# A change to a kernel

A Trainium2 kernel in raw Bass. Each change is traced through the code before it is run; then its result is given, and at the end why.

## The inputs

From the reference program:

~~~python
kernel_name = 'mk_decoder_preln_d1_seqx_r4_b651c7'
~~~

The reference program's inputs, by name, type and shape:

~~~text
x: float32 [8, 256, 256]
ctx_1024: float32 [8, 256, 256]
L0_attn_Wq: float32 [256, 256]
L0_attn_bq: float32 [256]
L0_attn_Wk: float32 [256, 256]
L0_attn_bk: float32 [256]
L0_attn_Wv: float32 [256, 256]
L0_attn_bv: float32 [256]
L0_attn_Wo: float32 [256, 256]
L0_attn_bo: float32 [256]
L0_xattn_wq_w: float32 [256, 256]
L0_xattn_wq_b: float32 [256]
L0_xattn_wk_w: float32 [256, 256]
L0_xattn_wk_b: float32 [256]
L0_xattn_wv_w: float32 [256, 256]
L0_xattn_wv_b: float32 [256]
L0_xattn_wc_w: float32 [256, 256]
L0_xattn_wc_b: float32 [256]
L0_ffn_Wr: float32 [256, 8]
L0_ffn_br: float32 [8]
L0_ffn_W1: float32 [8, 256, 1024]
L0_ffn_b1: float32 [8, 1024]
L0_ffn_W2: float32 [8, 1024, 256]
L0_ffn_b2: float32 [8, 256]
~~~

## The kernel

This version passes the check below. Parts that the changes do not touch are left out, as marked.

~~~python
from contextlib import ExitStack
import numpy as np
import concourse.bass as bass
from concourse import mybir
F32 = mybir.dt.float32
F16 = mybir.dt.float16
I32 = mybir.dt.int32
U32 = mybir.dt.uint32
ALU = mybir.AluOpType
ACT = mybir.ActivationFunctionType
AX = mybir.AxisListType
P = 128
BATCH, SEQ, D = 8, 256, 256
H, DH = 16, 16
KD = D // P
# ... lines 16 to 28 left out
SCALE = float(DH) ** -0.5
# ... lines 30 to 49 left out
    before = np.concatenate([e[None, :] < e[:, None], e[None, :] <= e[:, None]])
# ... lines 51 to 64 left out
def build(nc, x, ctxT, w_qkv, b_qkv, w_o, b_o, wx_q, wx_k, wx_v, wx_c, bx_q, bx_k, bx_v, bx_c,
          wr, br, w1, b1, w2, b2, cos, sin, cumsum_m, ident, rank_m, route_c, spare_x, spare_rows, rows, out):
    with ExitStack() as ctx:
# ... lines 68 to 70 left out
        def sem(name):
            return ctx.enter_context(nc.semaphore(name))
# ... lines 73 to 98 left out
        XC = 4 * P
        NC = TOKENS // XC
# ... lines 101 to 105 left out
        kv = sb("kv", [P, NC, KD, XC])
        weights_in = [*staged, *(kv[:, c].rearrange("p k s -> p (k s)") for c in range(2))]
# ... lines 108 to 138 left out
        k_relu = [early[:, NC + 2 + i] for i in range(2)]
# ... lines 140 to 178 left out
        bounds_of = sb("bounds_of", [P, 2 * E, E])
        bounds = sb("bounds", [P, 2 * E])
        place_of = sb("place_of", [P, NT, E])
        oh_place = sb("oh_place", [P, TOP, NT, E])
        place = sb("place", [P, TOP * NT])
        place_i = sb("place_i", [P, TOP * NT], I32)
        block_i = sb("block_i", [P, TOP * NT], I32)
        block_f = sb("block_f", [P, TOP * NT])
        pos = sb("pos", [P, TOP * NT])
        gate_parts = sb("gate_parts", [P, 2, TOP * NT], F16)
        table = sb("table", [P, TOP * NT, 3, NB], F16)
        reached = sb("reached", [P, NB + 1, E])
        owner = sb("owner", [P, NB + 1])
        spare_ids = sb("spare_ids", [P, NB])
        pos_oh = [X[:, i * 4 * P:(i + 1) * 4 * P].bitcast(F16).rearrange("p (j q) -> p j q", q=P) for i in range(TOP * NT // 8)]
        routing.close()
        scope = late
        hid = [sb(f"hid{i}", [P, KF, P]) for i in range(2)]
        hid_hi = [sb(f"hid_hi{i}", [P, KF, P], F16) for i in range(2)]
        hid_lo = [sb(f"hid_lo{i}", [P, KF, P], F16) for i in range(2)]
        gated_b2 = [sb(f"gated_b2{i}", [P, D]) for i in range(2)]
        y = [sb(f"y{i}", [P, D]) for i in range(2)]
        late.close()
        scope = ctx
        sb("before_w2", [P, (NC + 3) * KD * XC + 3 * TC * D + TC * (E + 2 * 8)])
        W2 = sb("W2", [P, E, KF, 2, D], F16)
        w1_now = [X[:, i * KD * DFF:(i + 1) * KD * DFF].bitcast(F16).rearrange("p (k h n) -> p k h n", k=KD, h=2) for i in range(2)]
        def const(name):
            at_, n = RC_AT[name]
            return route_sb[:, at_:at_ + n]
        s1_ps = ctx.enter_context(nc.psum_tensor("s1_ps", [P, 512], F32))
        s2_ps = [ctx.enter_context(nc.psum_tensor(f"s2_ps{i}", [P, 512], F32)) for i in range(2)]
        o_ps = ctx.enter_context(nc.psum_tensor("o_ps", [P, 512], F32))
        s_ps = [ctx.enter_context(nc.psum_tensor(f"s_ps{i}", [P, 4, SEQ], F32)) for i in range(2)]
        s_halves = [s_ps[i][:, 2 * j:2 * j + 2, :].rearrange("p h s -> p (h s)") for i in range(2) for j in range(2)]
        key_ps = [s_halves[0:2], s_halves[2:4]]
        x_ps = [s1_ps[:, :], s2_ps[0][:, :], s2_ps[1][:, :], *s_halves]
        rank_ps = s2_ps[0][:, 0:(NT + 1) * E].rearrange("p (t e) -> p t e", e=E)
        table_ps = s2_ps[1][:, 0:3 * NB]
        xgT_ps = [bank[:, 0:D].bitcast(F16).rearrange("p (h k s) -> p h k s", h=2, k=KD) for bank in (s1_ps, o_ps)]
        hid_ps = [s_ps[i][:, :, :].rearrange("p h s -> p (h s)").rearrange("p (m s) -> p m s", s=P) for i in range(2)]
        y_ps = [bank[:, 0:D] for bank in s2_ps]
        x0_loaded = sem("x0_loaded")
        x_loaded = sem("x_loaded")
        wqkv_loaded = sem("wqkv_loaded")
        wo_loaded = sem("wo_loaded")
        cross_loaded = sem("cross_loaded")
        stacks_cleared = sem("stacks_cleared")
        consts_set = sem("consts_set")
        half_set = sem("half_set")
        keys_cleared = sem("keys_cleared")
        id16_ready = sem("id16_ready")
        ln_stats = sem("ln_stats")
        ln_mv = sem("ln_mv")
        var_ready = sem("var_ready")
        guess_ready = sem("guess_ready")
        newton_step = sem("newton_step")
        ln_rstd = sem("ln_rstd")
        xn_ready = sem("xn_ready")
        s1_done = sem("s1_done")
        s1_moved = sem("s1_moved")
        v_ready = sem("v_ready")
        s2_done = sem("s2_done")
        s2_moved = [sem(f"s2_moved{i}") for i in range(2)]
        rot_c_ready = sem("rot_c_ready")
        rot_s_ready = sem("rot_s_ready")
        roped_ready = sem("roped_ready")
        hi_ready = sem("hi_ready")
        lo_ready = sem("lo_ready")
        even_kT_moved = sem("even_kT_moved")
        negm_ready = sem("negm_ready")
        xb_ready = sem("xb_ready")
        scores_ready = sem("scores_ready")
        exp_done = sem("exp_done")
        pv_done = sem("pv_done")
        o_scaled = sem("o_scaled")
        oT_ready = sem("oT_ready")
        rsums_ready = sem("rsums_ready")
        o_moved = sem("o_moved")
        wo_done = sem("wo_done")
# ... lines 259 to 264 stand in the diff
        x_done = sem("x_done")
        x_moved = [sem(f"x_moved{i}") for i in range(len(x_ps))]
        keys_loaded = sem("keys_loaded")
        ctx_loaded = [sem(f"ctx_loaded{i}") for i in range(NC)]
        xc_ready = sem("xc_ready")
        xc_normed = sem("xc_normed")
        x3_normed = sem("x3_normed")
        k_heads_ready = sem("k_heads_ready")
        ratio_ready = sem("ratio_ready")
        q_heads_ready = sem("q_heads_ready")
        mixed_ready = sem("mixed_ready")
        x3_high = sem("x3_high")
        x3_low = sem("x3_low")
        rows_stored = sem("rows_stored")
        x_stored = sem("x_stored")
        spare_stored = sem("spare_stored")
        best_found = sem("best_found")
        best_kept = sem("best_kept")
        route_loaded = sem("route_loaded")
        b2_loaded = sem("b2_loaded")
        gap_ready = sem("gap_ready")
        gap_exp = sem("gap_exp")
        choices_ready = sem("choices_ready")
        ranks_done = sem("ranks_done")
        routed = sem("routed")
        gates_split = sem("gates_split")
        table_ready = sem("table_ready")
        high_gates = sem("high_gates")
        pos_ready = sem("pos_ready")
        table_done = sem("table_done")
        experts_ready = sem("experts_ready")
        ids_ready = sem("ids_ready")
        ids_copied = sem("ids_copied")
        xg_transposed = [sem(f"xg_transposed{i}") for i in range(2)]
        first_xg_transposed = sem("first_xg_transposed")
        xgT_moved = sem("xgT_moved")
        first_done = sem("first_done")
        gelu_done = sem("gelu_done")
        hi_split = sem("hi_split")
        lo_split = sem("lo_split")
        second_done = sem("second_done")
        gated_b2_ready = sem("gated_b2_ready")
        y_ready = sem("y_ready")
        added = sem("added")
        w1_copied = sem("w1_copied")
        gathered = [sem(f"gathered{i}") for i in range(2)]
        w_loaded = [sem(f"w_loaded{i}") for i in range(4)]
        w_scaled = sem("w_scaled")
        w_high = sem("w_high")
        w_low = sem("w_low")
        second_low_dve = sem("second_low_dve")
        X_ORDER = [("xT", 0, 0, 0), ("xT", 0, 1, 0), ("q", 0, 0, 0), ("q", 0, 1, 0), ("xT", 1, 0, 0), ("xT", 1, 1, 0),
                   ("q", 1, 0, 0), ("q", 1, 1, 0), ("xT", 2, 0, 1), ("xT", 2, 1, 2), ("wc", 0, 0, 0), ("wc", 0, 1, 1),
                   ("q", 2, 0, 2), ("q", 2, 1, 0), ("wc", 1, 0, 1), ("wc", 1, 1, 2), ("x3T", 0, 0, 0), ("x3T", 0, 1, 1),
                   ("xT", 3, 0, 3), ("xT", 3, 1, 4), ("logits", 0, 0, 5), ("q", 3, 0, 6), ("q", 3, 1, 2), ("wc", 2, 0, 0),
                   ("wc", 2, 1, 1), ("xT", 4, 0, 3), ("xT", 4, 1, 4), ("q", 4, 0, 5), ("q", 4, 1, 6), ("x3T", 1, 0, 2),
                   ("x3T", 1, 1, 0), ("wc", 3, 0, 1), ("logits", 1, 0, 3), ("wc", 4, 0, 4), ("x3T", 2, 0, 5),
                   ("x3T", 2, 1, 6), ("logits", 2, 0, 2), ("x3T", 3, 0, 0), ("x3T", 3, 1, 1), ("logits", 3, 0, 3),
                   ("x3T", 4, 0, 4), ("x3T", 4, 1, 5), ("logits", 4, 0, 6)]
        def x_use(what, c, part=0):
            n = [u[:3] for u in X_ORDER].index((what, c, part))
            bank = X_ORDER[n][3]
            return n, bank, sum(u[3] == bank for u in X_ORDER[:n])
        def x_arrived(eng, what, c, part=0):
            n, bank, _ = x_use(what, c, part)
            eng.wait_ge(x_done, n + 1)
            return x_ps[bank], x_moved[bank]
        def x_left(eng, what, c, part=0):
            _, bank, before = x_use(what, c, part)
            eng.wait_ge(x_moved[bank], before + 1)
        LN_ORDER = [(2, 0), (2, 1), (2, 2), (2, 3), (3, 0), (3, 1), (2, 4), (3, 2), (3, 3), (3, 4)]
        def ln_use(which, c):
            n = LN_ORDER.index((which, c))
            base, before = n % LN_SETS * 4, sum(PIECES[p][1] for _, p in LN_ORDER[:n])
            return n, before, slice(base, base + PIECES[c][1])
        def tiles_to(c):
            return sum(PIECES[c])
        def beside(c):
            n = PIECES[c][1]
            return slice(n, 2 * n) if c == NP - 1 else slice(0, n)
# ... lines 345 to 360 left out
        def mixture(c, m):
            first, n = PIECES[c]
            return kv[:, first // TC, m, first % TC * P:(first % TC + n) * P]
# ... lines 364 to 522 left out
        def _(pool):
            nc.gpsimd.memset(minus_half[:, :], -0.5).then_inc(half_set, 1)
            pool.wait_ge(half_set, 1)
            def inverse_deviation(n, stats_done, of):
# ... lines 527 to 530 left out
                nc.gpsimd.tensor_scalar(var_eps[:, c], mv[:, of, 1], EPS, None, ALU.add).then_inc(var_ready, 1)
# ... lines 532 to 534 left out
                nc.gpsimd.tensor_tensor(newton[:, 0, c], guess[:, c], guess[:, c], ALU.mult).then_inc(newton_step, 1)
                pool.wait_ge(newton_step, 3 * n + 1)
                nc.gpsimd.tensor_tensor(newton[:, 1, c], newton[:, 0, c], var_eps[:, c], ALU.mult).then_inc(newton_step, 1)
                pool.wait_ge(half_set, 1)
                pool.wait_ge(newton_step, halved)
                nc.gpsimd.tensor_scalar(newton[:, 2, c], newton[:, 1, c], -0.5, 1.5, ALU.mult, ALU.add).then_inc(newton_step, 1)
                pool.wait_ge(newton_step, 3 * n + 3)
                nc.gpsimd.tensor_tensor(rstd[:, of], guess[:, c], newton[:, 2, c], ALU.mult).then_inc(ln_rstd, 1)
            def values(b, o):
# ... lines 544 to 547 left out
                nc.gpsimd.tensor_tensor(v1[o][:, :, :, 0:DH], v_raw[:, :, :].rearrange("p t (h d) -> p t h d", d=DH),
                                        bqkv_sb[:, 2 * D:].rearrange("p (h d) -> p h d", d=DH).unsqueeze(1)
                                        .to_broadcast([P, T, H, DH]), ALU.add).then_inc(v_ready, 1)
# ... lines 551 to 557 left out
            def add_output_bias(b):
# ... lines 559 to 561 left out
                nc.gpsimd.tensor_tensor(rows, rows, bo_sb[:, :].unsqueeze(1).to_broadcast([P, T, D]),
                                        ALU.add).then_inc(xb_ready, 1)
            def rotate(b, t):
                pool.wait_ge(s1_moved, S1_USES * b + U_QK[t] + 1)
                nc.gpsimd.tensor_tensor(
                    rot_c[:, t, :].rearrange("p (h d) -> p h d", d=DH),
                    qk[:, t, :].rearrange("p (h d) -> p h d", d=DH),
                    cos_sb[:, t, :].unsqueeze(1).to_broadcast([P, 2 * H, DH]), ALU.mult).then_inc(rot_c_ready, 1)
                pool.wait_ge(rot_c_ready, T * b + t + 1)
                pool.wait_ge(rot_s_ready, T * b + t + 1)
                nc.gpsimd.tensor_tensor(roped[:, t, :], rot_c[:, t, :], rot_s[:, t, :], ALU.add).then_inc(roped_ready, 1)
# ... lines 573 to 581 left out
            def shift(b, o, t):
# ... lines 583 to 587 left out
                nc.gpsimd.tensor_scalar(q_stack[o][:, t, :, ROW_MAX], mx[:, t, :], -1.0, None,
                                        ALU.mult).then_inc(negm_ready, 1)
            def ratios(c):
                for m in range(KD):
                    pool.wait_ge(cum_moved, KD * c + m + 1)
                    nc.gpsimd.tensor_tensor(kv[:, c, m, :], k_exp[c % 2][:, m, :], kv[:, c, m, :],
                                            ALU.mult).then_inc(ratio_ready, 1)
# ... lines 595 to 597 left out
            def add_cross_bias(c):
                pool.wait_ge(cross_loaded, CROSS_LOADS)
                pool.wait_ge(xc_normed, tiles_to(c))
                nc.gpsimd.tensor_tensor(chunk_rows(c), chunk_rows(c), bxc_sb[:, :].unsqueeze(1).to_broadcast([P, PIECES[c][1], D]),
                                        ALU.add).then_inc(xc_ready, 1)
            def mix(c):
                for m in range(KD):
                    pool.wait_ge(q_heads_ready, KD * c + m + 1)
                    nc.gpsimd.tensor_tensor(mixture(c, m), q_exp[:, m, tokens_beside(c)], mixture(c, m),
                                            ALU.mult).then_inc(mixed_ready, 1)
# ... lines 608 to 714 left out
            def gate_b2(i, o):
# ... lines 716 to 719 left out
                nc.gpsimd.tensor_tensor(gated_b2[o][:, :].unsqueeze(1), b2_sb[:, bass.ds(e, 1), :],
                                        block_gates[:, bass.ds(i, 1)].unsqueeze(2).to_broadcast([P, 1, D]),
                                        ALU.mult).then_inc(gated_b2_ready, 1)
            def add(i, o, copies):
                nc.gpsimd.tensor_copy(add_ids[o][:, :], block_rows[:, bass.ds(i, 1)]).then_inc(ids_copied, 1)
                copied, have, before = at(pool, copies + 1), at(pool, i + 1), at(pool, 16 * i)
                pool.wait_ge(half_set, 1)
                pool.wait_ge(ids_copied, copied)
                pool.wait_ge(y_ready, have)
                pool.wait_ge(added, before)
                nc.gpsimd.indirect_dma_start(out, bass.IndirectOffsetOnAxis(ap=add_ids[o][:, :], axis=0), y[o][:, :], None,
                                             compute_op=ALU.add).then_inc(added, 16)
            def block_step(two, o, ahead, e):
                i = 2 * two + o
                if ahead >= 3:
                    gather(i + 3, 1 - o, two + 1 + o, 3 + 2 * i)
                if isinstance(i, int) and i == 0:
                    pool.wait_ge(b2_loaded, 16)
                    pool.wait_ge(ids_ready, 3)
                gate_b2(i, o)
                add(i, o, 2 * i + 4 if ahead >= 3 else i + NB)
            for i in range(3):
                gather(i, i % 2, i // 2, i)
            blocks_in_turn(pool, block_step)
        @block.scalar
        def _(act):
            act.wait_ge(x0_loaded, 32)
            nc.scalar.copy(id16[:, :], id_sb[:, :]).then_inc(id16_ready, 1)
            def move_xnT(b):
                act.wait_ge(s1_done, S1_USES * b + U_XNT + 1)
                nc.scalar.copy(xnT[:, :, :], s1_ps[:, :].rearrange("p (k s) -> p k s", k=KD)).then_inc(s1_moved, 1)
            def move_v(b, t):
                act.wait_ge(s1_done, S1_USES * b + U_V[t] + 1)
                if t == 0 and (not isinstance(b, int) or b >= 1):
                    act.wait_ge(v_ready, b)
                nc.scalar.copy(v_raw[:, t, :], s1_ps[:, 0:D]).then_inc(s1_moved, 1)
            def high_parts(b, o, t):
                act.wait_ge(roped_ready, T * b + t + 1)
                heads = roped[:, t, :].rearrange("p (w h d) -> p w h d", w=2, d=DH)
                for w, dst in ((0, q_stack[o][:, t, :, 0:32].rearrange("p h (r d) -> p h r d", d=DH)),
                               (1, k_stack[:, t, :, :].rearrange("p h (r d) -> p h r d", d=DH)[:, :, 0:4:3, :])):
                    nc.scalar.copy(dst, heads[:, w].unsqueeze(2).to_broadcast([P, H, 2, DH])).then_inc(hi_ready, 1)
            def move_even_kT(b, o, r):
                bank, _ = s2_slot(b, U_KT[r])
                act.wait_ge(s2_done, S2_USES * b + U_KT[r] + 1)
                src = s2_ps[bank][:, :].bitcast(F16).rearrange("p (a s) -> p a s", s=SEQ)
                dst = kT[o][:, 8 * r:8 * r + 8, :].rearrange("p (a two) s -> p a two s", two=2)
                nc.scalar.copy(dst[0:64, :, 0, :], src[0:64]).then_inc(even_kT_moved, 1)
            def move_qmT(b, o, t):
                bank, _ = s2_slot(b, U_RT[t])
                act.wait_ge(s2_done, S2_USES * b + U_RT[t] + 1)
                src = s2_ps[bank][:, :].bitcast(F16).rearrange("p (a s) -> p a s", s=P)
                nc.scalar.copy(qmT[:, :, t * P:(t + 1) * P], src).then_inc(s2_moved[bank], 1)
            def exponentials(b, g):
                act.wait_ge(scores_ready, GROUPS * b + g + 1)
                if g >= 2:
                    act.wait_ge(pv_done, GROUPS * b + g - 1)
                nc.scalar.activation(probs[g % 2][:, :, :], s_ps[g % 2][:, :, :], ACT.Exp,
                                     scale=SCALE).then_inc(exp_done, 1)
            def first_layer(b, k):
                act.wait_ge(w_loaded[k], 16 * b + 16)
                nc.scalar.activation(staged[k][:, :], staged[k][:, :], ACT.Copy, scale=WSCALE).then_inc(w_scaled, 1)
                scaled = at(act, 2 * b + k + 1)
                act.wait_ge(consts_set, 3)
                act.wait_ge(w_scaled, scaled)
                nc.scalar.copy(W1[:, bass.ds(b, 1), k, 0, :], staged[k][:, :].unsqueeze(1)).then_inc(w_high, 1)
            def second_layer(u):
                place = second_place(u)
                high = second_half(W2[:, :, :, 0, :], u)
                act.wait_ge(w_loaded[place], 16 * second_loads(u))
                if u in DVE_HALVES:
                    nc.scalar.activation(high, loaded_half(u), ACT.Copy, scale=WSCALE).then_inc(w_high, 1)
                else:
                    nc.scalar.activation(loaded_half(u), loaded_half(u), ACT.Copy, scale=WSCALE).then_inc(w_scaled, 1)
                    act.wait_ge(w_scaled, 2 * E + pool_halves(u) + 1)
                    nc.scalar.copy(high, loaded_half(u)).then_inc(w_high, 1)
            def elu_parts(src, bias, exp, relu):
                nc.scalar.activation(exp, src, ACT.Exp, bias=bias)
                return nc.scalar.activation(relu, src, ACT.Relu, bias=bias)
            def key_parts(c):
                for m in range(KD):
                    act.wait_ge(k_done, KD * c + m + 1)
# ... lines 802 to 807 stand in the diff
                    if c == 0 and k == 0:
                        act.wait_ge(lo_ready, 3 * T * BATCH)
                    nc.scalar.copy(xT[:, k, tokens_beside(c)], src[:, 0:PIECES[c][1] * P]).then_inc(moved, 1)
            def query_parts(c):
                act.wait_ge(cross_loaded, CROSS_LOADS)
                for m in range(KD):
                    src, moved = x_arrived(act, "q", c, m)
                    if c > 0:
                        act.wait_ge(mixed_ready, KD * c)
                    elu_parts(src[:, 0:PIECES[c][1] * P], bxq_sb[:, m:m + 1], q_exp[:, m, tokens_beside(c)], q_relu[:, m, tokens_beside(c)]).then_inc(moved, 1)
            def move_x3T(c):
                for k in range(KD):
                    src, moved = x_arrived(act, "x3T", c, k)
                    if c > 0 and k == 0:
                        x_arrived(act, "logits", c - 1)
                    nc.scalar.copy(x3T[:, k, tokens_beside(c)], src[:, 0:PIECES[c][1] * P]).then_inc(moved, 1)
            def high_rows(c):
                act.wait_ge(x3_normed, tiles_to(c))
                if c == NC - 2:
                    act.wait_ge(q_heads_ready, KD * NP)
                elif c > 0:
                    act.wait_ge(rows_stored, 16 * min(c, NC - 2))
                nc.scalar.copy(row_parts(c)[:, :, 0:D], normalised(3, c)).then_inc(x3_high, 1)
            def step(j, o, stages, also):
                def probabilities(*groups):
                    for g in groups:
                        if stages[2]:
                            exponentials(j, g)
                        also(g + 1)
                also(0)
                if stages[0]:
                    move_xnT(j + 2)
                if stages[1]:
                    move_even_kT(j + 1, 1 - o, 1)
                probabilities(0, 1)
                if stages[0]:
                    first_layer(j + 2, 0)
                probabilities(2, 3, 4)
                if stages[0]:
                    high_parts(j + 2, o, 0)
                probabilities(5, 6, 7)
                if stages[0]:
                    high_parts(j + 2, o, 1)
                if stages[1]:
                    move_qmT(j + 1, 1 - o, 0)
                if stages[0]:
                    move_v(j + 2, 0)
                    move_v(j + 2, 1)
                also(9)
                if stages[0]:
                    first_layer(j + 2, 1)
                if stages[1]:
                    move_qmT(j + 1, 1 - o, 1)
                if stages[0]:
                    move_even_kT(j + 2, o, 0)
                also(10)
            def first_keys(n):
                if n == 1:
# ... lines 866 to 876 stand in the diff
                if n == 5:
                    query_parts(0)
                if n == 8:
                    move_xT(1)
                if n == 10:
                    query_parts(1)
            def last_mixing(n):
                if n == 2:
                    move_xT(2)
                if n == 4:
                    act.wait_ge(v_ready, BATCH)
                    second_layer(0)
                if n == 5:
                    second_layer(1)
                if n == 6:
                    query_parts(2)
                if n == 9:
                    move_x3T(0)
                if n == 10:
                    high_rows(0)
                    second_layer(2)
            act.wait_ge(consts_set, 3)
            iterations(act, step, (first_keys, last_keys), (first_mixing, last_mixing))
            act.wait_ge(o_moved, 1 + O_USES * BATCH)
            move_xT(3)
            query_parts(3)
            move_xT(4)
            second_layer(3)
            query_parts(4)
            move_x3T(1)
            high_rows(1)
            second_layer(4)
            move_x3T(2)
            high_rows(2)
            move_x3T(3)
            high_rows(3)
            move_x3T(4)
            high_rows(4)
            second_layer(5)
            act.wait_ge(gap_ready, 1)
            nc.scalar.activation(v_exp[:, :], v_gap[:, :], ACT.Exp).then_inc(gap_exp, 1)
            for u in range(6, 2 * E):
                second_layer(u)
            nc.scalar.activation(gelu_table[:, :], b1_sb[:, 0:1], ACT.Gelu_apprx_tanh)
            act.wait_ge(experts_ready, 2)
            def hidden(i, o):
                e = act.value_load(block_expert[0:1, bass.ds(i, 1)], min_val=0, max_val=E - 1)
                for m in range(KF):
                    have = at(act, 2 * i + m // (KF // 2) + 1)
                    split = at(act, 2 * i - 2)
                    act.wait_ge(consts_set, 3)
                    act.wait_ge(first_done, have)
                    if m == 0 and (not isinstance(i, int) or i >= 2):
                        act.wait_ge(lo_split, split)
                    nc.scalar.activation(hid[o][:, m, :], hid_ps[o][:, m, :], ACT.Gelu_apprx_tanh,
                                         bias=b1_sb[:, bass.ds(e * KF + m, 1)], scale=1 / WSCALE).then_inc(gelu_done, 1)
            def block_step(two, o, ahead, e):
                if ahead >= 1:
                    hidden(2 * two + o + 1, 1 - o)
            hidden(0, 0)
            blocks_in_turn(act, block_step)
        @block.vector
        def _(dve):
            def statistics(b):
                rows = seq_rows(b)
                if not isinstance(b, int) or b > 0:
                    dve.wait_ge(x_loaded, 16)
                for t in range(T):
                    nc.vector.bn_stats(stats[:, t, :], rows[:, t, :]).then_inc(ln_stats, 1)
                for t in range(T):
                    have = at(dve, T * b + t + 1)
                    dve.wait_ge(x0_loaded, 32)
                    dve.wait_ge(ln_stats, have)
                    nc.vector.bn_aggr(mv[:, t, :], stats[:, t, :]).then_inc(ln_mv, 1)
            def normalise(b):
                rows = seq_rows(b)
                dve.wait_ge(ln_rstd, b + 1)
                for t in range(T):
                    nc.vector.tensor_scalar(xn[:, t, :], rows[:, t, :], mv[:, t, 0:1], rstd[:, t:t + 1],
                                            ALU.subtract, ALU.mult).then_inc(xn_ready, 1)
            def add_bias(b, t):
                dve.wait_ge(s1_done, S1_USES * b + U_QK[t] + 1)
                nc.vector.tensor_tensor(qk[:, t, :], s1_ps[:, :], bqkv_sb[:, 0:2 * D], ALU.add).then_inc(s1_moved, 1)
            def rotate_swapped(b, t):
                dve.wait_ge(s1_moved, S1_USES * b + U_QK[t] + 1)
                src = qk[:, t, :].rearrange("p (h two e) -> p h two e", two=2, e=DH // 2)
                dst = rot_s[:, t, :].rearrange("p (h two e) -> p h two e", two=2, e=DH // 2)
                sn = sin_sb[:, t, :].rearrange("p (two e) -> p two e", two=2)
                for half in range(2):
                    last = nc.vector.tensor_tensor(
                        dst[:, :, half, :], src[:, :, 1 - half, :],
                        sn[:, half, :].unsqueeze(1).to_broadcast([P, 2 * H, DH // 2]), ALU.mult)
                last.then_inc(rot_s_ready, 1)
            def move_qT(b, r):
                bank, _ = s2_slot(b, U_QT[r])
                dve.wait_ge(s2_done, S2_USES * b + U_QT[r] + 1)
                src = s2_ps[bank][:, :].bitcast(F16).rearrange("p (a s) -> p a s", s=SEQ)
                nc.vector.tensor_copy(qT[:, 4 * r:4 * r + 4, :], src).then_inc(s2_moved[bank], 1)
            def move_odd_kT(b, o, r):
                bank, _ = s2_slot(b, U_KT[r])
                dve.wait_ge(s2_done, S2_USES * b + U_KT[r] + 1)
                src = s2_ps[bank][:, :].bitcast(F16).rearrange("p (a s) -> p a s", s=SEQ)
                dst = kT[o][:, 8 * r:8 * r + 8, :].rearrange("p (a two) s -> p a two s", two=2)
                nc.vector.tensor_copy(dst[64:128, :, 1, :], src[64:128]).then_inc(s2_moved[bank], 1)
            def maxima(b, first, count):
                for g in range(first, first + count):
                    t, pair = divmod(g, PAIRS)
                    bank, _ = s2_slot(b, U_SC[g])
                    dve.wait_ge(s2_done, S2_USES * b + U_SC[g] + 1)
                    nc.vector.reduce_max(mx[:, t, 2 * pair:2 * pair + 2],
                                         s2_ps[bank][:, :].rearrange("p (h s) -> p h s", h=2), AX.X).then_inc(s2_moved[bank], 1)
            def divide(b, half):
                dve.wait_ge(pv_done, GROUPS * b + 4 * half + 4)
                if half > 0:
                    dve.wait_ge(oT_ready, 2 * b + half)
                nc.vector.transpose(o_rows[:, :, :].rearrange("p c r -> p (c r)"), o_ps[:, :]).then_inc(o_moved, 1)
                dve.wait_ge(o_moved, 1 + O_USES * b + half + 1)
                nc.vector.reciprocal(rsums[:, :], o_rows[:, :, DH]).then_inc(rsums_ready, 1)
                dve.wait_ge(rsums_ready, 2 * b + half + 1)
                nc.vector.tensor_tensor(o_rows[:, :, 0:DH], o_rows[:, :, 0:DH],
                                        rsums[:, :].unsqueeze(2).to_broadcast([P, 2 * SEQ // 32, DH]),
                                        ALU.mult).then_inc(o_scaled, 1)
                dve.wait_ge(o_scaled, 2 * b + half + 1)
                nc.vector.transpose(oT[:, 2 * half:2 * half + 2, :].rearrange("p q s -> p (q s)"),
                                    o_rows[:, :, :].rearrange("p c r -> p (c r)")).then_inc(oT_ready, 1)
            def residual(b):
                dve.wait_ge(wo_done, b + 1)
                dve.wait_ge(xb_ready, b + 1)
                rows = seq_rows(b)
                nc.vector.tensor_tensor(rows, o_ps[:, :].rearrange("p (t d) -> p t d", t=T), rows,
                                        ALU.add).then_inc(o_moved, 1)
            def second_low(u):
                dve.wait_ge(w_high, 2 * E + u + 1)
                nc.vector.scalar_tensor_tensor(second_half(W2[:, :, :, 1, :], u), loaded_half(u), WSCALE,
                                               second_half(W2[:, :, :, 0, :], u), ALU.mult,
                                               ALU.subtract).then_inc(second_low_dve, 1)
            def key_heads(c):
                for m in range(KD):
                    dve.wait_ge(k_moved, KD * c + m + 1)
# ... lines 1016 to 1023 stand in the diff
                    dve.wait_ge(ratio_ready, KD * c + m + 1)
                    nc.vector.scalar_tensor_tensor(kv[:, c, m, :], key_ps[c % 2][m], bxv_sb[:, m:m + 1], kv[:, c, m, :],
                                                   ALU.add, ALU.mult).then_inc(v_moved, 1)
            def chunk_statistics(which, c):
                _, before, of = ln_use(which, c)
                if which == 3:
                    for half in halves(c):
                        x_left(dve, "wc", c, half)
                for t in range(PIECES[c][1]):
                    nc.vector.bn_stats(stats[:, t, :], chunk_rows(c)[:, t, :]).then_inc(ln_stats, 1)
                for t in range(PIECES[c][1]):
                    dve.wait_ge(ln_stats, XN0 + before + t + 1)
                    nc.vector.bn_aggr(mv[:, of.start + t, :], stats[:, t, :]).then_inc(ln_mv, 1)
            def normalise_chunk(which, c):
                n, _, of = ln_use(which, c)
                dst, normed = normalised(which, c), (xc_normed if which == 2 else x3_normed)
                if which == 2 and c == 0:
                    dve.wait_ge(s1_done, S1_USES * BATCH)
                elif which == 2:
                    x_arrived(dve, "xT", min(c, SHARERS) - 1, KD - 1)
                elif c == NC - 2:
                    x_arrived(dve, "xT", NP - 1, KD - 1)
                elif c > 0:
                    last = 0 if c == 1 else 1
                    x_arrived(dve, "x3T", last, KD - 1)
                    dve.wait_ge(x3_low, last + 1)
                dve.wait_ge(ln_rstd, LN0 + n + 1)
                for t in range(PIECES[c][1]):
                    i = of.start + t
                    nc.vector.tensor_scalar(dst[:, t, :], chunk_rows(c)[:, t, :], mv[:, i, 0:1], rstd[:, i:i + 1],
                                            ALU.subtract, ALU.mult).then_inc(normed, 1)
            def query_heads(c):
                for m in range(KD):
                    x_left(dve, "q", c, m)
                    nc.vector.scalar_tensor_tensor(q_exp[:, m, tokens_beside(c)], q_exp[:, m, tokens_beside(c)], 1.0, q_relu[:, m, tokens_beside(c)],
                                                   ALU.min, ALU.add).then_inc(q_heads_ready, 1)
            def cross_residual(c):
                dve.wait_ge(xc_ready, c + 1)
                for half in halves(c):
                    src, moved = x_arrived(dve, "wc", c, half)
                    part = chunk_rows(c)[:, 2 * half:2 * half + 2, :]
                    nc.vector.tensor_tensor(part, src.rearrange("p (t d) -> p t d", t=2), part, ALU.add).then_inc(moved, 1)
            def choose(c):
                src, moved = x_arrived(dve, "logits", c)
                first, n = PIECES[c]
                nc.vector.tensor_tensor(lg[:, 0:n, :], src[:, 0:n * E].rearrange("p (t e) -> p t e", e=E),
                                        br_sb[:, :].unsqueeze(1).to_broadcast([P, n, E]), ALU.add).then_inc(moved, 1)
                x_left(dve, "logits", c)
                for t in range(n):
                    nc.vector.max(best_v[:, t, :], lg[:, t, :]).then_inc(best_found, 1)
                for t in range(n):
                    dve.wait_ge(best_found, 2 * first + t + 1)
                    nc.vector.max_index(best_e[:, t, :], best_v[:, t, :], lg[:, t, :]).then_inc(best_found, 1)
                dve.wait_ge(best_found, 2 * first + 2 * n)
                tiles = slice(first, first + n)
                nc.vector.tensor_copy(top_v[:, :, tiles], best_v[:, 0:n, 0:TOP].rearrange("p t k -> p k t")).then_inc(best_kept, 1)
                nc.vector.tensor_copy(top_e[:, :, tiles], best_e[:, 0:n, 0:TOP].rearrange("p t k -> p k t")).then_inc(best_kept, 1)
            def step(j, o, stages, also):
                def s2_max(first, count):
                    if stages[1]:
                        maxima(j + 1, first, count)
                also(0)
                if stages[1]:
                    move_odd_kT(j + 1, 1 - o, 1)
                s2_max(0, 2)
                also(1)
                if stages[0]:
                    add_bias(j + 2, 0)
                s2_max(2, 2)
                also(2)
                if stages[0]:
                    rotate_swapped(j + 2, 0)
                s2_max(4, 3)
                also(3)
                if stages[2]:
                    divide(j, 0)
                also(4)
                s2_max(7, 1)
                if stages[0]:
                    add_bias(j + 2, 1)
# ... lines 1104 to 1231 left out
            nc.vector.tensor_tensor(oh_any[:, 0:NT, :], oh[:, 0], oh[:, 1], ALU.add).then_inc(choices_ready, 1)
            dve.wait_ge(gap_exp, 1)
            nc.vector.tensor_scalar(v_sum[:, :], v_exp[:, :], 1.0, None, ALU.add).then_inc(routed, 1)
            dve.wait_ge(routed, 2)
            nc.vector.reciprocal(gates[:, 0, :], v_sum[:, :]).then_inc(routed, 1)
            dve.wait_ge(routed, 3)
            nc.vector.tensor_tensor(gates[:, 1, :], v_exp[:, :], gates[:, 0, :], ALU.mult).then_inc(routed, 1)
            all_gates = gates[:, :, :].rearrange("p k t -> p (k t)")
            dve.wait_ge(routed, 4)
            nc.vector.tensor_scalar(gate_parts[:, 0, :], all_gates, GSCALE, None, ALU.mult).then_inc(gates_split, 1)
            dve.wait_ge(gates_split, 1)
            nc.vector.scalar_tensor_tensor(gate_parts[:, 1, :], all_gates, GSCALE, gate_parts[:, 0, :],
                                           ALU.mult, ALU.subtract).then_inc(gates_split, 1)
# ... lines 1245 to 1251 left out
            nc.vector.tensor_tensor(bounds_of[:, :, :], const("before").rearrange("p (w e) -> p w e", e=E),
                                    expert_blocks[:, :].unsqueeze(1).to_broadcast([P, 2 * E, E]), ALU.mult).then_inc(routed, 1)
# ... lines 1254 to 1256 left out
            nc.vector.scalar_tensor_tensor(place_of[:, :, :], bounds[:, 0:E].unsqueeze(1).to_broadcast([P, NT, E]), float(P),
                                           rank_ps[:, 0:NT, :], ALU.mult, ALU.add).then_inc(routed, 1)
            dve.wait_ge(routed, 9)
            nc.vector.tensor_tensor(oh_place[:, :, :, :], oh[:, :, :, :], place_of[:, :, :].unsqueeze(1).to_broadcast(by_choice),
                                    ALU.mult).then_inc(routed, 1)
# ... lines 1262 to 1271 left out
            nc.vector.scalar_tensor_tensor(pos[:, :], block_f[:, :], float(-P), place[:, :], ALU.mult, ALU.add).then_inc(routed, 1)
# ... lines 1273 to 1282 left out
            for w in range(2):
                nc.vector.tensor_tensor(table[:, :, 1 + w, :], table[:, :, 0, :],
                                        gate_parts[:, w, :].unsqueeze(2).to_broadcast(by_block), ALU.mult).then_inc(table_ready, 1)
            dve.wait_ge(table_ready, 2)
            for k in range(TOP):
                tiles = table[:, k * NT:(k + 1) * NT, 0, :]
                nc.vector.tensor_tensor(tiles, tiles, const("tokens").unsqueeze(2).to_broadcast([P, NT, NB]),
                                        ALU.mult).then_inc(table_ready, 1)
# ... lines 1291 to 1303 left out
            nc.vector.scalar_tensor_tensor(expert_pairs[:, :], two_by_two[:, :, 1], float(E), two_by_two[:, :, 0],
                                           ALU.mult, ALU.add).then_inc(experts_ready, 1)
            dve.wait_ge(table_done, 1)
            nc.vector.tensor_scalar(spare_ids[:, :], table_ps[:, 0:NB], 0.0, const("spare_row"), ALU.is_ge,
                                    ALU.mult).then_inc(routed, 1)
            dve.wait_ge(routed, 20)
            nc.vector.scalar_tensor_tensor(block_rows[:, :], table_ps[:, 0:NB], float(TOKENS), spare_ids[:, :],
                                           ALU.add, ALU.add).then_inc(ids_ready, 1)
            nc.vector.tensor_scalar(block_gates[:, :], table_ps[:, NB:2 * NB], 1 / GSCALE, None, ALU.mult).then_inc(high_gates, 1)
            dve.wait_ge(high_gates, 1)
            nc.vector.scalar_tensor_tensor(block_gates[:, :], table_ps[:, 2 * NB:], 1 / GSCALE, block_gates[:, :],
                                           ALU.mult, ALU.add).then_inc(ids_ready, 1)
            dve.wait_ge(ids_ready, 2)
            nc.vector.tensor_scalar(block_scales[:, :], block_gates[:, :], 1 / WSCALE, None, ALU.mult).then_inc(ids_ready, 1)
# ... lines 1318 to 1337 left out
            def gated_output(i, o):
# ... lines 1339 to 1344 left out
                nc.vector.scalar_tensor_tensor(y[o][:, :], y_ps[o], block_scales[:, bass.ds(i, 1)], gated_b2[o][:, :],
                                               ALU.mult, ALU.add).then_inc(y_ready, 1)
# ... lines 1347 to 1367 left out
        def _(pe):
# ... lines 1369 to 1462 left out
            def project_keys(c):
                pe.wait_ge(keys_loaded, KEYS_LOADS)
                pe.wait_ge(ctx_loaded[c], 16)
                for m in range(KD):
                    if c >= 2:
                        pe.wait_ge(v_moved, KD * (c - 2) + m + 1)
                    project_features(key_ps[c % 2][m], m, wxkv_sb[:, 0], ctx_sb[c]).then_inc(k_done, 1)
            def sum_keys(c):
                for m in range(KD):
                    pe.wait_ge(k_heads_ready, KD * c + m + 1)
                    for k in range(m + 1):
                        last = nc.tensor.matmul(key_ps[c % 2][m], cum_sb[:, k, m * P:(m + 1) * P], k_exp[c % 2][:, k, :],
                                                start=(k == 0), stop=(k == m))
                    last.then_inc(cum_done, 1)
            def project_values(c):
                for m in range(KD):
                    pe.wait_ge(cum_moved, KD * c + m + 1)
                    project_features(key_ps[c % 2][m], m, wxkv_sb[:, 1], ctx_sb[c]).then_inc(v_done, 1)
# ... lines 1481 to 1755 left out
~~~

## The check

Each version is built for the chip and then run in the instruction-level simulator with its race detector on. The run must end, and the outputs must be finite and agree with the reference within bounds. A version can fail by a data race, a semaphore race, a deadlock, NaN or inf, wrong values, a read of memory that it has not written, or a refusal by the build. The simulator fills memory that was never written with NaN and refuses most reads of bytes that still belong to an earlier tile.

## Change 1, to the kernel above

~~~diff
--- before.py
+++ after.py
@@ -259,6 +259,9 @@
         k_done = sem("k_done")
         k_moved = sem("k_moved")
         cum_done = sem("cum_done")
+        sums_logged = sem("sums_logged")
+        sums_guessed = sem("sums_guessed")
+        sums_tried = sem("sums_tried")
         cum_moved = sem("cum_moved")
         v_done = sem("v_done")
         v_moved = sem("v_moved")
@@ -802,6 +805,13 @@
                     if c >= 2:
                         act.wait_ge(ratio_ready, KD * (c - 1))
                     elu_parts(key_ps[c % 2][m], bxk_sb[:, m:m + 1], k_exp[c % 2][:, m, :], k_relu[c % 2][:, m, :]).then_inc(k_moved, 1)
+            def guess_inverses(c):
+                for m in range(KD):
+                    act.wait_ge(cum_done, KD * c + m + 1)
+                    nc.scalar.activation(kv[:, c, m, :], key_ps[c % 2][m], ACT.Ln).then_inc(sums_logged, 1)
+                for m in range(KD):
+                    act.wait_ge(sums_logged, KD * c + m + 1)
+                    nc.scalar.activation(kv[:, c, m, :], kv[:, c, m, :], ACT.Exp, scale=-1.0).then_inc(sums_guessed, 1)
             def move_xT(c):
                 for k in range(KD):
                     src, moved = x_arrived(act, "xT", c, k)
@@ -866,11 +876,19 @@
                     key_parts(0)
                 if n == 5:
                     key_parts(1)
+                if n == 7:
+                    guess_inverses(0)
+                if n == 8:
+                    guess_inverses(1)
                 if n == 10:
                     key_parts(2)
             def last_keys(n):
+                if n == 3:
+                    guess_inverses(2)
                 if n == 5:
                     key_parts(3)
+                if n == 6:
+                    guess_inverses(3)
             def first_mixing(n):
                 if n == 3:
                     move_xT(0)
@@ -1016,8 +1034,12 @@
                     nc.vector.scalar_tensor_tensor(k_exp[c % 2][:, m, :], k_exp[c % 2][:, m, :], 1.0, k_relu[c % 2][:, m, :],
                                                    ALU.min, ALU.add).then_inc(k_heads_ready, 1)
             def inverse_sums(c, m):
-                dve.wait_ge(cum_done, KD * c + m + 1)
-                nc.vector.reciprocal(kv[:, c, m, :], key_ps[c % 2][m]).then_inc(cum_moved, 1)
+                n = KD * c + m + 1
+                tried = k_relu[c % 2][:, m, :]
+                dve.wait_ge(sums_guessed, n)
+                nc.vector.scalar_tensor_tensor(tried, key_ps[c % 2][m], -1.0, kv[:, c, m, :], ALU.mult, ALU.mult).then_inc(sums_tried, 1)
+                dve.wait_ge(sums_tried, n)
+                nc.vector.scalar_tensor_tensor(kv[:, c, m, :], tried, 2.0, kv[:, c, m, :], ALU.add, ALU.mult).then_inc(cum_moved, 1)
             def weighted_values(c):
                 for m in range(KD):
                     dve.wait_ge(v_done, KD * c + m + 1)
~~~

### Trace

1. Diff in order.
   - Hunk 1: three semaphores, `sums_logged`, `sums_guessed` and `sums_tried`.
   - Hunk 2: ScalarE helper `guess_inverses(c)`. It reads PSUM `key_ps[c % 2][m]`, writes `kv[:, c, m, :]` with Ln, then rewrites it in place with Exp at scale -1.
   - Hunk 3: calls in ScalarE's prologue. `first_keys` runs chunk 0 at n=7 and chunk 1 at n=8. `last_keys` runs chunk 2 at n=3 and chunk 3 at n=6.
   - Hunk 4: `inverse_sums(c, m)` on VectorE. The `cum_done` wait and the `reciprocal` go. Two `scalar_tensor_tensor` instructions come in, with scratch `tried = k_relu[c % 2][:, m, :]`, and the second increments `cum_moved`.

2. Arithmetic. With sum s, Ln gives ln s and Exp gives g ≈ 1/s. The first VectorE instruction gives (s · -1) · g = -sg. The second gives (-sg + 2) · g, which is g(2 - sg), one Newton step for 1/s. If g has relative error e, the result has about e². The Trainium skill ("ScalarE: Activation LUTs") gives Exp a measured maximum of 165 ULP, about 2e-5, so after the step only fp32 rounding remains. Does the sum stay positive? Each head feature is min(exp, 1) + relu, which is above 0. Ln therefore meets a positive argument wherever the old reciprocal was finite, provided `cum_sb` sums with non-negative entries; its contents are left out, but its name and the earlier reciprocal fit that.

3. Operand legality. The first VectorE instruction has one PSUM tensor (`key_ps`) and one SBUF tensor (`kv`), within the limit of one PSUM tensor input. The second has two SBUF inputs, both starting at partition 0. Outputs are SBUF. ScalarE may read PSUM. Shapes: `key_ps[...][m]` is two rows of SEQ=256, so 512 fp32, one bank. `kv[:, c, m, :]` is XC = 4·128 = 512. `k_relu[...][:, m, :]` is also 512 wide, as `key_heads` uses it beside `k_exp`.

4. The removed `cum_done` wait. Does VectorE still read PSUM after the PE? ScalarE waits `cum_done >= KD*c+m+1`, issues Ln with `sums_logged`, waits on that, then Exp increments `sums_guessed`. VectorE waits `sums_guessed >= n`. For c=0, m=0 the values are cum_done 1, sums_logged 1, sums_guessed 1. For c=3, m=1 all three are 8. The PE completion precedes the VectorE read transitively, so the removed wait is replaced.

5. Bank conflict between ScalarE and VectorE. Could Ln on m=1 overlap VectorE's read of m=0? The Ln loop over both m is issued before the Exp loop, and m=1 is a different bank anyway (`s_halves[0:2]` are two banks). For one bank, Ln(m) completes before Exp(m), which completes before VectorE's read. A next chunk uses the other `s_ps` pair, so Ln(1) and VectorE's reads of chunk 0 touch different banks.

6. PE overwriting `key_ps`. `project_values(c)` waits `cum_moved >= KD*c+m+1`. That increment sits on the second VectorE instruction, issued after `sums_tried >= n`, so the PSUM read has ended. Ln ended earlier still. Chunk c+2's `project_keys` waits `v_moved`, later again.

7. The `kv` chain. Ln write, `sums_logged` wait, Exp in-place, `sums_guessed` wait, first VectorE read, `sums_tried` wait, second VectorE read and write, `cum_moved`. GpSimd's `ratios` waits `cum_moved`. No same-engine read-after-write relies on queue order. What about earlier users of `kv`? `weights_in` puts weights into `kv[:, c]` for c in 0, 1. The printed second-layer work starts in `last_mixing` n=4, long after the keys, and the loads' guards are left out; this write comes from ScalarE after `cum_done`, at a point no earlier in the chain than VectorE's old one.

8. The scratch `k_relu`. Is anything still reading it? `key_heads(c)` reads it with `k_heads_ready`; `sum_keys` waits that; `cum_done` follows; then Ln, Exp and VectorE. The last read therefore completes before the scratch write. Next writer: `key_parts(c+2)` on ScalarE, whose guard for c=2 is `ratio_ready >= KD*1` = 2, both halves of chunk 0. `ratio_ready` follows `cum_moved`, which follows the last read of `tried`. For c=3 it needs 4, covering chunk 1. The slot modulo 2 agrees.

9. Semaphore counts. `sums_logged` and `sums_guessed` come from ScalarE only, two per chunk, in order 0, 1, 2, 3. `sums_tried` comes from VectorE in the same order as `cum_moved`, whose absolute waits already demand order (c, m). Each `sums_logged` wait sees increments from one in-order engine. The printed list plus three is under the 256 on the core, of which some are reserved.

10. Deadlock, ScalarE side. Order: `key_parts(0)`, `key_parts(1)` (n=5), guess 0 (n=7), guess 1 (n=8), `key_parts(2)` (n=10), guess 2 (n=3), `key_parts(3)` (n=5), guess 3 (n=6).
    - `key_parts(2)` needs ratio 2, which needs guess 0: earlier in the queue.
    - `project_keys(2)` needs `v_moved` of chunk 0: also behind guess 0.
    - `key_parts(3)` needs ratio 4 and `v_moved` of chunk 1, behind guess 1: earlier.
    - Guess 2 needs `k_moved` of chunk 2, which is at n=10 of the preceding step. Guess 3 needs chunk 3, issued at n=5.

11. Deadlock across engines. Guess 1 at n=8 stands before `high_parts(..., 1)` and `move_v`. If the PE issued `sum_keys(1)` after its second V projection, which needs `move_v(0)` to free `s1_ps`, the queues would cycle. Likewise VectorE waiting in `inverse_sums(0, m)` must not hold back `rotate_swapped(…, 0)`, needed by `high_parts(..., 0)` before n=6; that call follows `also(2)`. PE and VectorE placements of the key work are left out, so this stays unproved. The printed requirement that `key_parts(2)` at n=10 already sees chunk 0's values finished is compatible with n=7 for guess 0.

12. Do attention scores share these banks while keys run? `exponentials` needs `stages[2]`, and the key work sits in the two prologue steps; `iterations` is left out, but the old VectorE read had the same window, and ScalarE's reads lie inside the span from `cum_done` to `cum_moved`.

13. Weighing. Data order, counts, operands and arithmetic close on printed lines, but for the contents of `cum_sb`, the loads' guards and `iterations`, which are left out. The riskiest new access is the scratch write into `k_relu[c % 2]`, closed by `act.wait_ge(ratio_ready, KD * (c - 1))` and the `cum_done` chain. The remaining doubt is a cycle of queues from guess 1 at n=8 or guess 3 at n=6, for which no printed line gives evidence. The forecast is a pass, with deadlock as the main alternative.

Verdict before the run: it passes the check (chance of passing: 74 in 100).

### Result

The version passed the check.

## Why change 1 passed

A near version failed with a data race:

~~~text
RaceCondition: Single-core race (core 0)
READ(kv) without proper synchronization with prior op WRITE(kv) which is Activation instruction #15, but this READ is only synchronized with Activation instructions through #7.
Prior Instruction I-1181 : ACT Activation wait:S[cum_done]>=1 out=[dt.float32@kv_set:[[4096, 128], [1, 512]]] in=[dt.float32@s_ps0_set:[[1024, 128], [1, 512]], 0, 1, 0] func=ActivationFunctionType.Ln 
Current Instruction I-1182 : ACT Activation out=[dt.float32@kv_set:[[4096, 128], [1, 512]]] in=[dt.float32@kv_set:[[4096, 128], [1, 512]], 0, -1, 0] func=ActivationFunctionType.Exp  update:S[sums_guessed]++1
~~~

From that version to this one:

~~~diff
--- before.py
+++ after.py
@@ -260,4 +260,5 @@
         k_moved = sem("k_moved")
         cum_done = sem("cum_done")
+        sums_logged = sem("sums_logged")
         sums_guessed = sem("sums_guessed")
         sums_tried = sem("sums_tried")
@@ -808,5 +809,7 @@
                 for m in range(KD):
                     act.wait_ge(cum_done, KD * c + m + 1)
-                    nc.scalar.activation(kv[:, c, m, :], key_ps[c % 2][m], ACT.Ln)
+                    nc.scalar.activation(kv[:, c, m, :], key_ps[c % 2][m], ACT.Ln).then_inc(sums_logged, 1)
+                for m in range(KD):
+                    act.wait_ge(sums_logged, KD * c + m + 1)
                     nc.scalar.activation(kv[:, c, m, :], kv[:, c, m, :], ACT.Exp, scale=-1.0).then_inc(sums_guessed, 1)
             def move_xT(c):
~~~

The easiest break is ScalarE reading back its own output: `guess_inverses` writes `kv[:, c, m, :]` with Ln, and the Exp then reads the same bytes. The near version issued the Exp straight after an Ln that incremented nothing. Its message names that pair: I-1182 (Exp) reads `kv` after the write of I-1181 (Ln, Activation instruction #15), but this read is synchronized only with Activation instructions through #7. The `cum_done` wait on the Ln orders the PE before it, not the Ln before the Exp.

Here the Ln carries `.then_inc(sums_logged, 1)`, and a second loop has `act.wait_ge(sums_logged, KD * c + m + 1)` before each Exp. With KD = 2 the waits run from 1 (c=0, m=0) to 8 (c=3, m=1), matching one increment per Ln. The rule that decides is the message's: a read needs synchronization with the prior write, even on one engine.

The other new links hold too. VectorE waits `sums_guessed >= n`, which carries `cum_done` through the Ln. `sums_tried >= n` orders its own scratch read. `cum_moved` sits on its last instruction, so `project_values` cannot overwrite the bank early. `key_parts(c)` for c >= 2 waits `ratio_ready` of KD * (c - 1), that is 2 and 4, before it rewrites `k_relu[c % 2]`.

The trace in hindsight. The forecast was right. Step 7 decided it: it lists the "`sums_logged` wait" between the Ln write and the in-place Exp and relies on no queue order, which is the link the near version lacked. Step 2 bounds only Exp's error and gives no figure for Ln's; the pass shows that the values agree within the check's bounds. Steps 11 and 12 rested on the left-out PE and VectorE placement and on `iterations`, and step 10's "preceding step" order did as well. The pass settles, for the simulator, the deadlock doubt about guess 1 at n=8 and guess 3 at n=6. The final weighing named `k_relu` as the riskiest access, while the near version's run broke on `kv`. Behaviour on a chip: not run.

To carry over. When one computation is split into two instructions on the same engine through a buffer, check that a wait or an explicit drain between them shows the first complete; a wait on the original producer does not order the pair.
